# Block-aligned layout for the second layer's row table: block starts rounded to whole tiles, zero fill of tails and spare tiles, and a direct tile sequence in the pair phase

A Trainium2 kernel in raw Bass, reviewed for correctness before it was run.

## The reference

~~~python
import numpy as np
import jax
import jax.numpy as jnp
def _softmax(x, axis=-1):
    return jax.nn.softmax(x, axis=axis)
def _gelu(x):
    return jax.nn.gelu(x, approximate=True)
def _silu(x):
    return jax.nn.silu(x)
def _sigmoid(x):
    return jax.nn.sigmoid(x)
def _layernorm(x, axis=-1, eps=1e-05):
    m = jnp.mean(x, axis=axis, keepdims=True)
    v = jnp.var(x, axis=axis, keepdims=True)
    return (x - m) / jnp.sqrt(v + eps)
def _scatter_add(tgt, idx, src, axis=0):
    return tgt.at[idx].add(src)
def _segment_sum(src, seg, n):
    return jax.ops.segment_sum(src, seg, n)
kernel_name = 'mk_gnn_resnorm_d2_gnn_r8_28f723'
def setup_inputs(seed: int=0):
    np.random.seed(seed)
    _w = jnp.asarray
    def _rec_inputs():
        import jax
        import jax.numpy as jnp
        _gk = jax.random.key(seed)
        x = -0.000202 + 1 * jax.random.normal(jax.random.fold_in(_gk, 1), (6250, 128), jnp.float32)
        src = jax.random.randint(jax.random.fold_in(_gk, 2), (100000,), 0, 6250, jnp.int32)
        dst = jnp.minimum((6250 * jax.random.uniform(jax.random.fold_in(_gk, 3), (100000,)) ** 2.0).astype(jnp.int32), 49999)
        _o = jnp.argsort(dst, stable=True)
        src = src[_o]
        dst = dst[_o]
        edge_weight = jax.random.uniform(jax.random.fold_in(_gk, 12), (100000,), jnp.float32, 0.0, 0.999999)
        return (x, src, dst, edge_weight)
    x, src, dst, edge_weight = _rec_inputs()
    def _L0_gnn_setup():
        import jax, jax.numpy as jnp
        import numpy as np
        N_NODES = 6250
        N_EDGES = 100000
        D_IN = 128
        U = 128
        H = 128
        key = jax.random.key(seed)
        ks = jax.random.split(key, 8)
        s = lambda d: 1.0 / np.sqrt(d)
        x = jax.random.normal(ks[0], (N_NODES, D_IN), dtype=jnp.float32)
        edge_index = jax.random.randint(ks[1], (2, N_EDGES), 0, N_NODES, dtype=jnp.int64)
        W1 = jax.random.normal(ks[2], (D_IN, U), dtype=jnp.float32) * s(D_IN)
        b1 = jax.random.normal(ks[3], (U,), dtype=jnp.float32) * 0.01
        W2 = jax.random.normal(ks[4], (2 * U, H), dtype=jnp.float32) * s(2 * U)
        b2 = jax.random.normal(ks[5], (H,), dtype=jnp.float32) * 0.01
        W3 = jax.random.normal(ks[6], (H, H), dtype=jnp.float32) * s(H)
        b3 = jax.random.normal(ks[7], (H,), dtype=jnp.float32) * 0.01
        return {'x': x, 'edge_index': edge_index, 'W1': W1, 'b1': b1, 'W2': W2, 'b2': b2, 'W3': W3, 'b3': b3}
    _L0_gnn_all = _L0_gnn_setup()
    _L0_gnn_in = {k: v for k, v in _L0_gnn_all.items() if k in ('W1', 'b1', 'W2', 'b2', 'W3', 'b3')}
    del _L0_gnn_all
    def _L1_gnn_setup():
        import jax, jax.numpy as jnp
        import numpy as np
        N_NODES = 12500
        N_EDGES = 200000
        D_IN = 128
        D_OUT = 128
        key = jax.random.key(seed)
        k1, k2, k3, k4 = jax.random.split(key, 4)
        X = jax.random.normal(k1, (N_NODES, D_IN), dtype=jnp.float32)
        edge_index = jax.random.randint(k2, (2, N_EDGES), 0, N_NODES, dtype=jnp.int32)
        edge_values = jax.random.uniform(k3, (N_EDGES,), dtype=jnp.float32)
        W = jax.random.normal(k4, (D_OUT, D_IN), dtype=jnp.float32) * 0.01
        b = jnp.zeros((D_OUT,), dtype=jnp.float32)
        return {'X': X, 'edge_index': edge_index, 'edge_values': edge_values, 'W': W, 'b': b}
    _L1_gnn_all = _L1_gnn_setup()
    _L1_gnn_in = {k: v for k, v in _L1_gnn_all.items() if k in ('W', 'b')}
    del _L1_gnn_all
    return {'x': x, 'src': src, 'dst': dst, 'edge_weight': edge_weight, 'L0_gnn_W1': _L0_gnn_in['W1'], 'L0_gnn_b1': _L0_gnn_in['b1'], 'L0_gnn_W2': _L0_gnn_in['W2'], 'L0_gnn_b2': _L0_gnn_in['b2'], 'L0_gnn_W3': _L0_gnn_in['W3'], 'L0_gnn_b3': _L0_gnn_in['b3'], 'L1_gnn_W': _L1_gnn_in['W'], 'L1_gnn_b': _L1_gnn_in['b']}
def reference(x, src, dst, edge_weight, L0_gnn_W1, L0_gnn_b1, L0_gnn_W2, L0_gnn_b2, L0_gnn_W3, L0_gnn_b3, L1_gnn_W, L1_gnn_b):
    import jax
    import jax.numpy as jnp
    def _L0_gnn_ref(x, edge_index, W1, b1, W2, b2, W3, b3):
        import jax, jax.numpy as jnp
        import numpy as np
        N_NODES = 6250
        N_EDGES = 100000
        D_IN = 128
        U = 128
        H = 128
        h = x @ W1 + b1
        src = edge_index[0]
        dst = edge_index[1]
        h_i = h[dst]
        h_j = h[src]
        e = jnp.concatenate([h_i, h_j - h_i], axis=-1)
        m = jax.nn.relu(e @ W2 + b2)
        m = jax.nn.relu(m @ W3 + b3)
        out = jax.ops.segment_max(m, dst, num_segments=N_NODES)
        return jax.nn.relu(out)
    def _L1_gnn_ref(X, edge_index, edge_values, W, b):
        import jax, jax.numpy as jnp
        import numpy as np
        N_NODES = 12500
        N_EDGES = 200000
        D_IN = 128
        D_OUT = 128
        dst = edge_index[0]
        src = edge_index[1]
        msgs = edge_values[:, None] * X[src]
        AX = jax.ops.segment_sum(msgs, dst, num_segments=X.shape[0])
        return jnp.einsum('nd,od->no', AX, W) + b
    edge_index = jnp.stack([src, dst])
    x = _layernorm(x + _L0_gnn_ref(x, edge_index, L0_gnn_W1, L0_gnn_b1, L0_gnn_W2, L0_gnn_b2, L0_gnn_W3, L0_gnn_b3), axis=-1)
    x = _layernorm(x + _L1_gnn_ref(x, edge_index, edge_weight, L1_gnn_W, L1_gnn_b), axis=-1)
    return x
_drawn_inputs = setup_inputs
def setup_inputs(seed=0):
    import zlib
    import numpy as np
    out = dict(_drawn_inputs(seed))
    spreads = {'L1_gnn_b': (0.0, 0.1)}
    factors = {'L0_gnn_b1': 8.0, 'L0_gnn_b2': 8.0, 'L0_gnn_b3': 5.819}
    for name, (base, spread) in spreads.items():
        noise = np.random.default_rng([zlib.crc32(name.encode()), seed]).standard_normal(out[name].shape)
        drawn = base * np.exp(spread * noise) if base else spread * noise
        out[name] = jnp.asarray(drawn.astype(out[name].dtype))
    for name, factor in factors.items():
        out[name] = (out[name] * factor).astype(out[name].dtype)
    return out
~~~

## The kernel before

This version passed the check below.

Parts that the change does not touch are left out, as marked.

~~~python
import concourse.bass as bass
from concourse import mybir
from contextlib import ExitStack
P = 128
D = 128
N = 6250
E = 100000
H = -(-N // P)
NP = P * H
HX = -(-H // 4) * 4
GT = 4
GE = GT * P
TA = 2 * GT
PA = 98
T = PA * TA
EP = T * P
G = T // GT
UN = 4
IT = G // UN
RING = 3 * UN
RB = 6
AHEAD = 4
LATE = 2
ITR = G // RING
EPA = TA * P
LASTN = N - (H - 1) * P
LASTE = E - (PA - 1) * EPA
CH = 7
CN = CH * P
NORM = [8, 8, 8, 8, 8, 6, 3]
NC = len(NORM)
XL = 16
NBK = H
SL = 3
CK = 2
FR = P
K = T // CK
GK = GT // CK
SLOTS = SL * FR
KW = D + 1
RW = 400
NF = K
NPAIR = NF + NBK - 1
PU = 20
PL = 10
PS = 5
AHEAD = 4
RR = 3 * UN
RS = RR // GK
SLOT_STEPS = 3
SB = 4
ST = SB * GT
NV = 6
PERM_LAG = 6
PERM_STEPS = 4
RELS = 8192
ROUND = 12582912.0
THIRD = 1.0 / 3.0
NB = -(-H // GT)
LO = 64
WIDE = LO + NBK
SPLIT = 4
EPS = 1e-5
WEIGHTS, CONSTS = 6, 14
assert sum(NORM) == H and SPLIT * CH % GT == 0 and H == CH * CH and G % UN == 0 and NPAIR % PU == 0 and CK * P + (SL - 1) * NBK <= SL * FR and RR % (2 * GK) == 0 and G % SB == 0 and RING % SB == 0 and N < RELS and 0 < LASTE <= EPA and 0 < LASTN <= P
ALU = mybir.AluOpType
ACT = mybir.ActivationFunctionType
AX_X = mybir.AxisListType.X
# ... lines 69 to 71 left out
BF = mybir.dt.bfloat16
def gnn_kernel(nc, x, src, dst, edge_weight, W1, b1, W2, b2, W3, b3, WL, bL, out):
    ds = bass.ds
    IOA = bass.IndirectOffsetOnAxis
    with ExitStack() as ctx:
        def sb(name, shape, dt=F32):
            return ctx.enter_context(nc.sbuf_tensor(name, shape, dt))
        def psum(name, shape):
            return ctx.enter_context(nc.psum_tensor(name, shape, F32))
        def sem(name):
            return ctx.enter_context(nc.semaphore(name))
        def dram(name, shape, dt=F32):
            return nc.dram_tensor(name, shape, dt, kind="Internal").ap()
        q_tab = dram("q_tab", [NP, D])
        seg_tab = dram("seg_tab", [EP, D])
        p_tab = dram("p_tab", [HX * P, D])
        tab = dram("tab", [NF * P, RW])
        dst_tab = dram("dst_tab", [T, P])
        base_tab = dram("base_tab", [1, T], I32)
        seg_row_tab = dram("seg_row_tab", [G, 2, GE], U8)
        rel_tab = dram("rel_tab", [SL * K, P], U8)
        xw_tab = dram("xw_tab", [HX * P, D])
        ident = sb("ident", [P, P])
# ... lines 95 to 125 left out
        whole = sb("whole", [P, 3 * HX * D + 8 * EPA])
        x_sb, p_sb, q_sb = (whole[:, k * HX * D:(k + 1) * HX * D].rearrange("p (h d) -> p h d", d=D) for k in range(3))
        edge_part = [whole[0:PA, 3 * HX * D + k * EPA:3 * HX * D + (k + 1) * EPA] for k in range(8)]
        dst_i, src_i = (a.bitcast(I32) for a in edge_part[0:2])
        dst_f, cid, src_f, cont, w_a, rel = edge_part[2:]
        xw = whole[:, 3 * HX * D:4 * HX * D].rearrange("p (h d) -> p h d", d=D)
        node_row = whole[:, 3 * HX * D:3 * HX * D + NP]
        qg = whole[:, 3 * HX * D:3 * HX * D + RING * GE].rearrange("p (r t d) -> p r t d", t=GT, d=D)
        norm_cols = [slice(sum(NORM[:c]), sum(NORM[:c + 1])) for c in range(NC)]
        chunk_of = [c for c in range(NC) for _ in range(NORM[c])]
        prev_i = sb("prev_i", [PA, 1], I32)
        prev_f = sb("prev_f", [PA, 1])
        cid_off = sb("cid_off", [PA, 1])
# ... lines 139 to 187 left out
        lots, total, moved, passed = (whole[0:NBK, 3 * HX * D + k * NPAIR:3 * HX * D + k * NPAIR + (K, K, K, NPAIR)[k]] for k in range(4))
        begin = sb("begin", [NBK, 1])
        last_f = sb("last_f", [NBK, 1])
        last_i = sb("last_i", [NBK, 1], I32)
        turn = sb("turn", [NBK, 1])
        acc_at = sb("acc_at", [1, NPAIR], I32)
        tile_at = sb("tile_at", [1, NPAIR], I32)
        m1 = sb("m1", [P, 2, GE])
        slot_vals = sb("slot_vals", [P, SL * K, 2])
        slot_cols = slot_vals[:, :, :].rearrange("p k v -> p (k v)")
        run = sb("run", [P, 2, GE])
        run_e = sb("run_e", [P, UN, GT, D])
        l1 = lambda at, n: whole[:, at:at + n]
# ... lines 201 to 238 left out
        pq_banks = [t_ps, z_ps]
        tile_ps = [s_ps, t_ps, s_ps]
        edge_rows = [by_col(m1), slot_cols[:, 0:CH * D].rearrange("p (h d) -> p h d", d=D), by_col(run), spare_rows,
                     row_bc[:, :, :].rearrange("p a e -> p (a e)").bitcast(F32).rearrange("p (h d) -> p h d", d=D)]
        COUNT, MANY = GT * NBK, GT * NBK + GK * NBK
        firsts_bank, step_bank = s_ps[0:WIDE, 0, 0:K], s_ps[0:WIDE, 0, 0:K]
        begin_bank, passed_bank = s_ps[0:NBK, 1, 0:1], t_ps[:, 0, 0:NPAIR]
        fat_bank = [z_ps, t_ps, m1_ps]
        sum_bank = [a[:, k, 0:D] for a in (m1_ps, z_ps, t_ps) for k in range(2)][:PS]
        VALS = MANY + GK
        VG = GK * SL * NV
        vals_of = lambda s: s_ps[:, s, VALS:VALS + SB // 2 * VG]
        rel_banks = [z_ps[:, 0, :], z_ps[:, 1, :], m1_ps[:, 0, :]]
# ... lines 252 to 257 left out
        dve_own, counted = sem("dve_own"), sem("counted")
        sp_waited, act_waited = sem("sp_waited"), sem("act_waited")
        opens_done, cid_sum = sem("opens_done"), sem("cid_sum")
        tabs_ready, dst_st, tabs_st = sem("tabs_ready"), sem("dst_st"), sem("tabs_st")
# ... lines 262 to 273 left out
        p_ps, p_ev, p_st = map(sem, ("p_ps", "p_ev", "p_st"))
        blk_done, slot_ps, slot_step, slot_done, many_ev = map(sem, ("blk_done", "slot_ps", "slot_step", "slot_done", "many_ev"))
        first_done, occ_ps = sem("first_done"), sem("occ_ps")
        xw_st = sem("xw_st")
        lots_done, firsts_ps, sums_done, begin_ps, moved_done, step_ps, step_done = map(
            sem, ("lots_done", "firsts_ps", "sums_done", "begin_ps", "moved_done", "step_ps", "step_done"))
        turn_done, passed_ps, pairs_done, blocks_done = map(sem, ("turn_done", "passed_ps", "pairs_done", "blocks_done"))
        fat_zero = sem("fat_zero")
        q_ld = [sem(f"q_ld{s}") for s in range(RING)]
        oh_done, m1_done, relu1, z_done, relu2, run_done, t_done, run_ev = map(
            sem, ("oh_done", "m1_done", "relu1", "z_done", "relu2", "run_done", "t_done", "run_ev"))
        run_st = [sem(f"run_st{s}") for s in range(UN)]
        seg_ld = [sem(f"seg_ld{k}") for k in range(NC)]
# ... lines 287 to 290 left out
        rel_split, rel_ps, rel_rows_done, rel_st = map(sem, ("rel_split", "rel_ps", "rel_rows_done", "rel_st"))
        xw_ps, xw_even, xw_odd = map(sem, ("xw_ps", "xw_even", "xw_odd"))
        pick_done, later_done, keys_done = map(sem, ("pick_done", "later_done", "keys_done"))
        at_ps, at_ev, fat_ps, fat_ev = map(sem, ("at_ps", "at_ev", "fat_ps", "fat_ev"))
        fat_st = [sem(f"fat_st{s}") for s in range(RS)]
        pair_ld = row_ld + win_ld
        rows_numbered = sem("rows_numbered")
        node_hot_done, sum_ps, sum_done, out_done, out_st = map(sem, ("node_hot_done", "sum_ps", "sum_done", "out_done", "out_st"))
        def grp(i, r, n=UN):
            return n * i + r
        def i_of(i, r, n=UN):
            return n // UN * i + r // UN
        def runs(i, r, n=UN):
            return not isinstance(i, int) or 0 <= n * i + r < G
        def old(i, r, n=UN):
            return not isinstance(i, int) or n * i + r >= 0
        def turn_of(i, r):
# ... lines 308 to 317 left out
        def _(pool):
            nc.gpsimd.memset(ident[:], 0.0).then_inc(consts_a, 1)
            nc.gpsimd.memset(shift[:], 0.0).then_inc(consts_a, 1)
            nc.gpsimd.memset(corner[:], 0.0).then_inc(consts_a, 1)
# ... lines 322 to 324 left out
            kw = dict(allow_small_or_imprecise_dtypes=True)
            nc.gpsimd.iota(chunk_at[:], pattern=[[CN, CH]], base=0, channel_multiplier=0, **kw).then_inc(consts, 1)
            nc.gpsimd.iota(iota_n[:], pattern=[[1, CN]], base=0, channel_multiplier=0, **kw).then_inc(consts, 1)
            nc.gpsimd.iota(lasts[:, TA:TA + 1], pattern=[[0, 1]], base=0, channel_multiplier=TA, **kw).then_inc(consts, 1)
            nc.gpsimd.iota(node_id[:], pattern=[[P, H]], base=0, channel_multiplier=1, **kw).then_inc(consts, 1)
            nc.gpsimd.iota(iota_p[:], pattern=[[0, 1]], base=0, channel_multiplier=1, **kw).then_inc(consts, 1)
            nc.gpsimd.iota(iota_f[:], pattern=[[1, P]], base=0, channel_multiplier=0, **kw).then_inc(consts, 1)
            pool.wait_ge(consts_a, 6)
            nc.gpsimd.affine_select(out=ident[:], in_=ident[:], compare_op=ALU.not_equal, fill=1.0, base=0,
                                    pattern=[[-1, P]], channel_multiplier=1).then_inc(consts, 1)
# ... lines 335 to 344 left out
            nc.gpsimd.affine_select(out=corner[:], in_=corner[:], compare_op=ALU.not_equal, fill=1.0, base=1 - P,
                                    pattern=[[1, P]], channel_multiplier=P).then_inc(consts, 1)
            pool.wait_ge(consts, CONSTS - 1)
            nc.gpsimd.affine_select(out=diff[:], in_=ident[:], compare_op=ALU.not_equal, fill=-1.0, base=-1,
                                    pattern=[[1, P]], channel_multiplier=-1).then_inc(consts, 1)
            pool.wait_ge(wt_ld, 16 * WEIGHTS)
            nc.gpsimd.tensor_tensor(wpq[:, 0, :], w2[:, 0, :], w2[:, 1, :], ALU.subtract).then_inc(wpq_done, 1)
            nc.gpsimd.tensor_copy(wpq[:, 1, :], w2[:, 1, :]).then_inc(wpq_done, 1)
            pool.wait_ge(dst_st, 16)
            for c in range(CH):
                k = c % len(edge_rows)
                pool.wait_ge(tile_found, c + 1)
                if c >= len(edge_rows):
                    pool.wait_ge(counted, c - len(edge_rows) + 1)
                for h in range(CH):
                    pool.indirect_dma_start(edge_rows[k][:, h, :], None, dst_tab[:, :],
                                            IOA(ap=tile_i[:, c * CH + h:c * CH + h + 1], axis=0)).then_inc(tile_rows[k], 16)
            pool.wait_ge(q_st, 16 * (HX // GT))
            pool.wait_ge(p_ev, HX // GT)
            for g in range(G):
                if g >= AHEAD:
                    pool.wait_ge(m1_done, g - AHEAD + 1)
                for j in range(GT):
                    t = GT * g + j
                    pool.indirect_dma_start(qg[:, g % RING, j, :], None, q_tab[:, :], IOA(ap=src_ti[:, t:t + 1], axis=0)).then_inc(q_ld[g % RING], 16)
            for s in range(UN):
                pool.wait_ge(run_st[s], 16 * IT)
            pool.wait_ge(vals_ps, G)
            for h in range(H):
                pool.indirect_dma_start(rows[:, h, :], None, seg_tab[:, :],
                                        IOA(ap=end_i[:, h:h + 1], axis=0)).then_inc(seg_ld[chunk_of[h]], 16)
            pool.wait_ge(fat_zero, 1)
            for u in range(G // 2):
                if u + 1 < G // 2:
                    pool.wait_ge(fat_ps, 2 * GK * (u + 2))
                pool.wait_ge(at_ev, 2 * u + 2)
                pool.wait_ge(keys_done, 2 * u + 2)
                for k in range(2 * GK * u, 2 * GK * (u + 1)):
                    pool.wait_ge(fat_ev, k + 1)
                    pool.indirect_dma_start(tab[:, :], IOA(ap=row_at[0:FR, k:k + 1], axis=0), fat[0:FR, k % RR, :], None).then_inc(fat_st[k // GK % RS], 16)
        @block.sync
        def _(sp):
# ... lines 387 to 389 left out
            sp.dma_start(dst_i[0:cut, :], ev(dst)[0:cut, :]).then_inc(dst_ld, 16)
            sp.wait_ge(pads_set, 2)
            sp.dma_start(prev_i[1:PA, :], ev(dst)[:, EPA - 1:EPA], allow_slow_non_contiguous=True).then_inc(dst_ld, 16)
            sp.dma_start(dst_i[cut:PA - 1, :], ev(dst)[cut:PA - 1, :]).then_inc(dst_ld, 16)
            sp.dma_start(dst_i[PA - 1:PA, 0:LASTE], tail(dst)).then_inc(dst_ld, 16)
            sp.wait_ge(tabs_ready, 1)
            sp.dma_start(dst_tab.rearrange("(p k) e -> p (k e)", p=PA), dst_f[:, :]).then_inc(dst_st, 16)
            sp.wait_ge(pads_set, 4)
            for a, sbuf, s in ((src, src_i, src_ld), (edge_weight, w_a, w_ld)):
                sp.dma_start(sbuf[0:cut, :], ev(a)[0:cut, :]).then_inc(s, 16)
                sp.dma_start(sbuf[cut:PA - 1, :], ev(a)[cut:PA - 1, :]).then_inc(s, 16)
                sp.dma_start(sbuf[PA - 1:PA, 0:LASTE], tail(a)).then_inc(s, 16)
            sp.wait_ge(tabs_ready, 2)
            sp.dma_start(base_tab.rearrange("a (p k) -> p (a k)", p=PA), base_i[:, :], allow_slow_non_contiguous=True).then_inc(base_ld, 16)
            for a, sbuf in ((seg_row_tab[:, 0, :], rel_u8), (seg_row_tab[:, 1, :], cont_u8)):
                sp.dma_start(a.rearrange("(p q) e -> p q e", p=PA),
# ... lines 406 to 413 left out
            def rows0(g):
                sp.dma_start(row_bc[:, g % RB, :], seg_row_tab.rearrange("g a e -> g (a e)")[g:g + 1, :]
                             .to_broadcast([P, 2 * GE])).then_inc(row_ld[g % RB], 16)
            def rows1(g):
                sp.dma_start(row_bc[:, g % UN, 0:GK * SLOTS], rel_tab.rearrange("(g k) e -> g (k e)", k=GK * SL)[g:g + 1, :]
                             .to_broadcast([P, GK * SLOTS])).then_inc(row_ld[g % UN], 16)
            bases = {}
            def windows(table, g):
                if g % 2 == 0:
                    _, bases[0] = nc.values_load_multi_w_load_instructions(
                        base_row[0:1, GT * g:GT * (g + 2)], engines=bass.OrderedEngineSet([mybir.EngineType.SP]), min_val=0, max_val=NP,
                        skip_runtime_bounds_check_because="a count of segments opened before a tile is below the count of nodes")
                for j in range(GT):
                    sp.dma_start(win[:, g % UN, j, :], table[ds(bases[0][GT * (g % 2) + j], P), :]).then_inc(win_ld[g % UN], 16)
            sp.wait_ge(counted, CH)
            for r in range(RB):
# ... lines 430 to 437 left out
            for g in range(G + LATE):
                if g + UN < G:
                    sp.wait_ge(m1_done, g + 1)
                    sp.sem_inc(sp_waited, 1)
                    windows(p_tab, g + UN)
                if LATE <= g and g - LATE + RB < G:
                    sp.wait_ge(run_done, g - LATE + 1)
                    sp.sem_inc(sp_waited, 1)
                    rows0(g - LATE + RB)
            sp.wait_ge(rel_rows_done, len(rel_banks))
            full_rows = SL * K // P
            sp.dma_start(rel_tab[0:full_rows * P, :].rearrange("(j p) e -> p j e", p=P),
                         rel_rows[:, 0:full_rows * P].rearrange("p (j e) -> p j e", e=P)).then_inc(rel_st, 16)
            sp.dma_start(rel_tab[full_rows * P:SL * K, :], rel_rows[0:SL * K - full_rows * P, full_rows * P:(full_rows + 1) * P]).then_inc(rel_st, 16)
            sp.wait_ge(rel_st, 32)
            for r in range(UN):
                rows1(r)
            for b in range(HX // GT):
                sp.wait_ge((xw_even, xw_odd)[b % 2], b // 2 + 1)
                sp.dma_start(xw_tab.rearrange("(h p) d -> p h d", p=P)[:, b * GT:(b + 1) * GT, :], xw[:, b * GT:(b + 1) * GT, :]).then_inc(xw_st, 16)
            def chunks(g):
                if g % 4 == 0:
# ... lines 460 to 462 left out
                for c in range(GK):
                    sp.dma_start(win[:, g % UN, CK * c:CK * (c + 1), :], xw_tab[ds(bases[1][GK * (g % 4) + c], CK * P), :].rearrange("(j p) d -> p j d", p=P)
                                 ).then_inc(win_ld[g % UN], 16)
            sp.wait_ge(xw_st, 16 * (HX // GT))
            for g in range(UN):
                chunks(g)
            for u in range(-1, G // 2):
                if u >= 0 and u + 2 < G // 2:
                    sp.wait_ge(fat_ps, 2 * GK * (u + 1))
                    sp.sem_inc(sp_waited, 1)
                    for g in (2 * u + UN, 2 * u + UN + 1):
                        chunks(g)
                if u + 3 < G // 2:
                    sp.wait_ge(pick_done, 2 * (u + 1) + 2)
                    for g in (2 * u + UN + 2, 2 * u + UN + 3):
                        rows1(g)
            for s in range(RS):
                sp.wait_ge(fat_st[s], 16 * GK * len(range(s, G, RS)))
            def pair_rows(i, r):
                sp.wait_ge(sum_ps, grp(i, r - PL, PU) + 1)
                sp.sem_inc(sp_waited, 1)
                _, at = nc.values_load_multi_w_load_instructions(
                    tile_at[0:1, ds(grp(i, r, PU), 1)], engines=bass.OrderedEngineSet([mybir.EngineType.SP]), min_val=0, max_val=NF - 1,
                    skip_runtime_bounds_check_because="a pair's tile of rows is one of the table's")
                sp.dma_start(loaded[:, r % PL, :], tiles[ds(at[0], 1)].rearrange("a p w -> (a p) w")).then_inc(pair_ld[r % PL], 16)
            for r in range(0, PL, 2):
                _, first_at = nc.values_load_multi_w_load_instructions(
                    tile_at[0:1, r:r + 1], engines=bass.OrderedEngineSet([mybir.EngineType.SP]), min_val=0, max_val=NF - 1,
                    skip_runtime_bounds_check_because="a pair's tile of rows is one of the table's")
                sp.dma_start(loaded[:, r, :], tiles[ds(first_at[0], 1)].rearrange("a p w -> (a p) w")).then_inc(pair_ld[r], 16)
            for r in range(PL, PU, 2):
                pair_rows(0, r)
            with sp.Fori(1, NPAIR // PU) as i:
                for r in range(0, PU, 2):
                    pair_rows(i, r)
            for c, cols in enumerate(norm_cols):
                sp.wait_ge(out_done, c + 1)
# ... lines 500 to 504 left out
        def _(act):
# ... lines 506 to 509 left out
            load_x(0)
            for k, a in enumerate((b1, b2, b3)):
                act.dma_start(bias[:, k:k + 1], a.rearrange("(p a) -> p a", a=1)).then_inc(wt_ld, 16)
            act.wait_ge(dst_st, 16)
            for k in range(1, len(x_ld) - 1):
                load_x(k)
            act.wait_ge(pads_set, 5)
            act.dma_start(x_sb[0:LASTN, H - 1, :], x[(H - 1) * P:N, :]).then_inc(x_ld[-1], 16)
            act.dma_start(w3[:], W3).then_inc(late_ld, 16)
            act.dma_start(bl_bc[:], bL.rearrange("(a d) -> a d", a=1).to_broadcast([P, D])).then_inc(late_ld, 16)
            act.wait_ge(wT_ps, 2)
            nc.scalar.activation(wT[:, :, :], z_ps[:, 0, 0:2 * D].rearrange("p (k d) -> p k d", d=D), ACT.Copy).then_inc(wT_sb, 1)
            act.wait_ge(wf_ps, 1)
# ... lines 523 to 565 left out
            def run_copy(i, r):
                act.wait_ge(t_done, grp(i, r) + 1)
                if old(i, r - UN):
                    act.wait_ge(run_st[r % UN], 16 * i_of(i, r))
                nc.scalar.activation(run_e[:, r % UN, :, :], t_ps[:, r % 2, :].rearrange("p (t d) -> p t d", d=D), ACT.Copy).then_inc(run_ev, 1)
            def store(i, r):
                act.wait_ge(run_ev, grp(i, r) + 1)
                act.dma_start(seg_tab.rearrange("(g t e) d -> g e t d", e=P, t=GT)[ds(grp(i, r), 1)].rearrange("a e t d -> (a e) t d"),
                              run_e[:, r % UN, :, :]).then_inc(run_st[r % UN], 16)
            def many_copy(i, r):
                act.wait_ge(slot_done, grp(i, r) + 1)
                nc.scalar.activation(many[:, ds(GK * grp(i, r), GK)], s_ps[0:NBK, r % 2, MANY:MANY + GK], ACT.Copy).then_inc(many_ev, 1)
            def step0(i, r):
                for part, lag in ((relu_1, 2), (relu_2, 3), (run_copy, 4), (many_copy, 2), (store, 4)):
                    if runs(i, r - lag):
                        part(i, r - lag)
            for r in range(UN):
                step0(0, r)
            with act.Fori(1, IT) as i:
                for r in range(UN):
                    step0(i, r)
            for r in range(4):
                step0(IT, r)
            def roots(n, c):
                act.wait_ge(var_done, n * NC + c + 1)
                cols = norm_cols[c]
                nc.scalar.activation(std[:, cols], mv[:, cols, 1], ACT.Sqrt, bias=eps[:]).then_inc(std_done, 1)
            roots(0, 0)
# ... lines 594 to 602 left out
            def row_at_ev(i, r):
                act.wait_ge(at_ps, grp(i, r, RING) + 1)
                nc.scalar.activation(row_at[0:FR, ds(GK * grp(i, r, RING), GK)], s_ps[0:FR, r % 2, 0:GK], ACT.Identity, bias=iota_p[0:FR, :]).then_inc(at_ev, 1)
            def fat_copy(i, r):
                for c in range(GK):
# ... lines 608 to 623 left out
                    step1(i, r)
            for r in range(G - RING * ITR):
                step1(ITR, r)
            for s in range(RS):
                act.wait_ge(fat_st[s], 16 * GK * len(range(s, G, RS)))
            def pair_rows(i, r):
                act.wait_ge(sum_ps, grp(i, r - PL, PU) + 1)
                act.sem_inc(act_waited, 1)
                _, at = nc.values_load_multi_w_load_instructions(
                    tile_at[0:1, ds(grp(i, r, PU), 1)], engines=bass.OrderedEngineSet([mybir.EngineType.Activation]), min_val=0, max_val=NF - 1,
                    skip_runtime_bounds_check_because="a pair's tile of rows is one of the table's")
                act.dma_start(loaded[:, r % PL, :], tiles[ds(at[0], 1)].rearrange("a p w -> (a p) w")).then_inc(pair_ld[r % PL], 16)
            for r in range(1, PL, 2):
                _, first_at = nc.values_load_multi_w_load_instructions(
                    tile_at[0:1, r:r + 1], engines=bass.OrderedEngineSet([mybir.EngineType.Activation]), min_val=0, max_val=NF - 1,
                    skip_runtime_bounds_check_because="a pair's tile of rows is one of the table's")
                act.dma_start(loaded[:, r, :], tiles[ds(first_at[0], 1)].rearrange("a p w -> (a p) w")).then_inc(pair_ld[r], 16)
            for r in range(PL + 1, PU, 2):
                pair_rows(0, r)
            with act.Fori(1, NPAIR // PU) as i:
                for r in range(1, PU, 2):
                    pair_rows(i, r)
            for c, cols in enumerate(norm_cols):
                roots(1, c)
# ... lines 648 to 653 left out
        def _(dve):
# ... lines 655 to 659 left out
            V = nc.vector
            V.memset(prev_i[:], -1).then_inc(pads_set, 1)
            V.memset(dst_i[96:PA, LASTE:], N).then_inc(pads_set, 1)
            V.memset(src_i[96:PA, LASTE:], N).then_inc(pads_set, 1)
            V.memset(w_a[96:PA, LASTE:], 0.0).then_inc(pads_set, 1)
            V.memset(x_sb[:, H - 1:HX, :], 0.0).then_inc(pads_set, 1)
            V.memset(col_off_i[:, H:], 0)
            V.memset(ones_b[:], 1.0)
            V.memset(unit_b[:], 1.0 / P)
            V.memset(keep[:, :, 1:], 1.0)
            V.memset(keep[:, :, 0:1], 0.0)
            V.memset(rows3[:, :, 0:1], 0.0)
            link(V.memset(start[:, H:H + 1], 0.0))
# ... lines 673 to 680 left out
            def node_partition(c):
# ... lines 682 to 685 left out
                V.scalar_tensor_tensor(node_oh[0:PA, s, 0:CN], iota_n[0:PA, :], last_c[:, c:c + 1], above[0:PA, s, 0:CN],
                                       ALU.is_le, ALU.mult).then_inc(node_oh_done, 1)
            def node_tile(c):
                cols = slice(c * CH, (c + 1) * CH)
# ... lines 690 to 908 left out
            def scales(n, c):
                cols = norm_cols[c]
                dve.wait_ge(std_done, n * NC + c + 1)
                link(V.reciprocal(rstd[:, cols], std[:, cols]))
                V.scalar_tensor_tensor(shift_by[:, cols], mv[:, cols, 0], -1.0, rstd[:, cols], ALU.mult, ALU.mult).then_inc(rstd_done, 1)
            dve.wait_ge(m1_done, G)
            dve.wait_ge(t_done, G)
            dve.wait_ge(many_ev, G)
            link(V.tensor_scalar(many[:], many[:], 1.0, THIRD, ALU.add, ALU.mult))
            V.tensor_scalar(lots[:], many[:], ROUND, ROUND, ALU.add, ALU.subtract).then_inc(lots_done, 1)
            dve.wait_ge(lots_done, 1)
            one_hots(range(min(H, hot_late)))
            dve.wait_ge(firsts_ps, 1)
            V.tensor_copy(firsts[:], firsts_bank)
            link(V.tensor_scalar(moved[:], firsts_bank[0:NBK], -1.0, float(FR), ALU.mult, ALU.add))
            link(V.scalar_tensor_tensor(lots[:], moved[:], is_last[0:NBK, :], lots[:], ALU.mult, ALU.max))
            V.tensor_tensor_scan(total[:], lots[:], lots[:], 0.0, ALU.add, ALU.max).then_inc(sums_done, 1)
            link(V.tensor_tensor(moved[:], lots[:], firsts[0:NBK], ALU.add))
            dve.wait_ge(sums_done, 1)
            link(V.tensor_tensor(moved[:], total[:], moved[:], ALU.subtract))
            dve.wait_ge(begin_ps, 1)
            link(V.tensor_copy(begin[:], begin_bank))
            V.tensor_scalar(moved[:], moved[:], begin[:, :], None, ALU.add).then_inc(moved_done, 1)
            link(V.tensor_scalar(last_f[:], total[:, K - 1:K], begin[:, :], -1.0, ALU.add, ALU.add))
            link(V.tensor_scalar(last_i[:], last_f[:], 0.0, None, ALU.max))
            link(V.tensor_scalar(last_i[:], last_i[:], 7, None, ALU.logical_shift_right))
            link(V.tensor_copy(last_f[:], last_i[:]))
            link(V.tensor_tensor(turn[:], last_f[:], iota_p[0:NBK, :], ALU.add))
            V.tensor_scalar(passed[:], iota_n[0:NBK, 0:NPAIR], turn[:, :], None, ALU.is_gt).then_inc(turn_done, 1)
            dve.wait_ge(vals_in, 2 * G // SB)
            link(V.tensor_copy(comb_i[:], slot_vals[:, :, 0]))
            link(V.tensor_scalar(rel_i[:], comb_i[:], RELS.bit_length() - 1, None, ALU.logical_shift_right))
            V.tensor_copy(rel_f[:], rel_i[:]).then_inc(rel_split, 1)
            dve.wait_ge(rel_split, 1)
            V.scalar_tensor_tensor(slot_vals[:, :, 0], rel_f[:], -float(RELS), slot_vals[:, :, 0], ALU.mult, ALU.add).then_inc(rel_split, 1)
            dve.wait_ge(step_ps, 1)
            link(V.tensor_scalar(step_hi[:], step_bank, 1.0 / 256.0, ROUND, ALU.mult, ALU.add))
            link(V.tensor_scalar(step_hi[:], step_hi[:], ROUND, 256.0, ALU.subtract, ALU.mult))
            V.tensor_copy(step_b[0:LO, :], step_hi[0:LO])
            V.tensor_tensor(step_b[LO:WIDE, :], step_bank[LO:WIDE], step_hi[LO:WIDE], ALU.subtract).then_inc(step_done, 1)
            dve.wait_ge(passed_ps, 1)
            V.tensor_scalar(acc_at[:], passed_bank[0:1, :], float(P), None, ALU.mult)
            V.scalar_tensor_tensor(tile_at[:], passed_bank[0:1, :], -1.0, iota_n[0:1, 0:NPAIR], ALU.mult, ALU.add).then_inc(pairs_done, 1)
            for k, bank in enumerate(rel_banks):
                dve.wait_ge(rel_ps, k + 1)
                n = min(GE, -(-SL * K // P) * P - k * GE)
                V.tensor_copy(rel_rows[:, k * GE:k * GE + n], bank[:, 0:n]).then_inc(rel_rows_done, 1)
            for k in range(UN):
                dve.wait_ge(run_st[k], 16 * IT)
# ... lines 958 to 978 left out
            def later_blocks(i, r):
# ... lines 980 to 982 left out
                V.tensor_tensor(later[:, s, :, :], iota_f[0:WIDE, 0:FR].unsqueeze(1).to_broadcast([WIDE, GK, FR]),
                                firsts[:, ds(GK * grp(i, r, RING), GK)].unsqueeze(2).to_broadcast([WIDE, GK, FR]), ALU.is_ge).then_inc(later_done, 1)
            def keys(i, r):
                k = GK * r % RR
# ... lines 987 to 997 left out
            def bias_added(c):
                cols = norm_cols[c]
                V.tensor_tensor(acc[:, cols, :], acc[:, cols, :], bl_bc[:, :].unsqueeze(1).to_broadcast([P, NORM[c], D]), ALU.add).then_inc(res_done, 1)
            dve.wait_ge(placed, 2 * H)
            dve.wait_ge(late_ld, 32)
# ... lines 1003 to 1005 left out
                V.tensor_copy(xw[:, b * GT:(b + 1) * GT, :], by_block(place_ps[b % len(place_ps)])).then_inc(xw_odd, 1)
            dve.wait_ge(xw_ps, HX // GT)
            for r in range(RING):
                step1(0, r)
                if r < UN:
                    bias_added(r)
            dve.wait_ge(xw_st, 16 * (HX // GT))
            for c in range(CH):
                V.tensor_scalar(node_row[:, c * CN:(c + 1) * CN], iota_n[:], float(c * CN), None, ALU.add).then_inc(rows_numbered, 1)
            with dve.Fori(1, ITR) as i:
                for r in range(RING):
                    step1(i, r)
            for r in range(G - RING * ITR + LATE):
                step1(ITR, r)
            for c in range(UN, NC):
                bias_added(c)
            dve.wait_ge(res_done, NC)
            def pair_hot(i, r, at):
                dve.wait_ge(pair_ld[r % PL], PAIRS0[r % PL] + 16 * (PU // PL * i + r // PL + 1))
                if old(i, r - PS, PU):
                    dve.wait_ge(sum_ps, grp(i, r - PS, PU) + 1)
                V.tensor_tensor(node_hot[:, r % PS, :, :], node_row[:, ds(at, P)].unsqueeze(1).to_broadcast([P, SL, P]),
                                loaded[:, r % PL, 0:SL * KW].rearrange("p (q w) -> p q w", w=KW)[:, :, D:KW].to_broadcast([P, SL, P]),
                                ALU.is_equal).then_inc(node_hot_done, 1)
            def pair_add(i, r, at):
                dve.wait_ge(sum_ps, grp(i, r, PU) + 1)
                if old(i, r - 1, PU):
                    dve.wait_ge(sum_done, grp(i, r, PU))
                V.tensor_tensor(acc_cols[:, ds(at, D)], acc_cols[:, ds(at, D)], sum_bank[r % PS], ALU.add).then_inc(sum_done, 1)
            def blocks_at(first, n):
                _, at = nc.values_load_multi_w_load_instructions(
                    acc_at[0:1, ds(first, n)], engines=bass.OrderedEngineSet([mybir.EngineType.DVE]), min_val=0, max_val=(NBK - 1) * D,
                    skip_runtime_bounds_check_because="a pair's block of nodes is one of the 49")
                return at
            def pairs(i, ahead):
                at = blocks_at(PU * i, PU + ahead)
                for r in range(PU):
                    if r + AHEAD < PU + ahead:
                        pair_hot(i, r + AHEAD, at[r + AHEAD])
                    pair_add(i, r, at[r])
            dve.wait_ge(fat_ps, K)
            dve.wait_ge(rows_numbered, CH)
            first_at = blocks_at(0, AHEAD)
            for r in range(AHEAD):
                pair_hot(0, r, first_at[r])
            pairs(0, AHEAD)
            with dve.Fori(1, NPAIR // PU - 1) as i:
                pairs(i, AHEAD)
            pairs(NPAIR // PU - 1, 0)
            dve.wait_ge(sum_done, NPAIR)
            for c in range(NC + 1):
                if c >= 1:
# ... lines 1058 to 1061 left out
        def _(pe):
# ... lines 1063 to 1209 left out
            def second(i, r):
                s = r % 2
                pe.wait_ge(relu1, grp(i, r, RING) + 1)
                if old(i, r - 2, RING):
                    pe.wait_ge(run_done, grp(i, r - 2, RING) + 1)
                mm(z_ps[:, s, :], lhsT=w3[:], rhs=m1[:, s, :], start=True, stop=True).then_inc(z_done, 1)
            def by_edge(i, r):
                s = r % 2
# ... lines 1218 to 1232 left out
                    step0(i, r)
            for r in range(G - RING * ITR + PERM_LAG + 1):
                step0(ITR, r)
            pe.wait_ge(lots_done, 1)
            mm(firsts_bank, lhsT=after_w[:], rhs=lots[:], start=True, stop=True).then_inc(firsts_ps, 1)
            pe.wait_ge(sums_done, 1)
            mm(begin_bank, lhsT=after[0:NBK, 0:NBK], rhs=total[:, K - 1:K], start=True, stop=True).then_inc(begin_ps, 1)
            pe.wait_ge(moved_done, 1)
            mm(step_bank, lhsT=diff_w[:], rhs=moved[:], start=True, stop=True).then_inc(step_ps, 1)
            pe.wait_ge(turn_done, 1)
            pe.wait_ge(run_ev, G)
            mm(passed_bank, lhsT=ones[0:NBK, :], rhs=passed[:], start=True, stop=True).then_inc(passed_ps, 1)
            pe.wait_ge(rel_split, 1)
            for k, bank in enumerate(rel_banks):
                for a in range(k * GE, min((k + 1) * GE, SL * K), P):
                    n = min(P, SL * K - a)
                    last = nc.tensor.transpose(bank[0:n, a - k * GE:a - k * GE + P], rel_f[:, a:a + n], ident[:])
                last.then_inc(rel_ps, 1)
# ... lines 1251 to 1307 left out
_INS = ["x", "src", "dst", "edge_weight", "L0_gnn_W1", "L0_gnn_b1", "L0_gnn_W2", "L0_gnn_b2", "L0_gnn_W3", "L0_gnn_b3",
        "L1_gnn_W", "L1_gnn_b"]
def kernel(**inputs):
# ... lines 1311 to 1315 left out
    for name in _INS:
        a = np.ascontiguousarray(inputs[name])
        arrays[f"in_{name}_dram"] = a
        args.append(nc.dram_tensor(f"in_{name}_dram", a.shape, mybir.dt.from_np(a.dtype), kind="ExternalInput").ap())
    out = nc.dram_tensor("out_dram", (N, D), F32, kind="ExternalOutput").ap()
# ... lines 1321 to 1324 left out
~~~

## The change

The second layer's rows are packed so that every block of 128 nodes starts on a whole 128-row tile of `tab`. Each tile then belongs to one block, and pair t simply loads tile t. Node keys shrink to the low seven bits and are compared with `iota_f`, so `node_row`, `tile_at` and the per-pair address loads on SP and ACT go away. Rows that no chunk fills are zeroed beforehand: ACT clears the tiles past `NF` during the first edge loop, SP clears each block's last tile, and Pool waits for both before it scatters.

~~~diff
--- before.py
+++ after.py
@@ -84,9 +84,9 @@
             return nc.dram_tensor(name, shape, dt, kind="Internal").ap()
         q_tab = dram("q_tab", [NP, D])
         seg_tab = dram("seg_tab", [EP, D])
         p_tab = dram("p_tab", [HX * P, D])
-        tab = dram("tab", [NF * P, RW])
+        tab = dram("tab", [NPAIR * P, RW])
         dst_tab = dram("dst_tab", [T, P])
         base_tab = dram("base_tab", [1, T], I32)
         seg_row_tab = dram("seg_row_tab", [G, 2, GE], U8)
         rel_tab = dram("rel_tab", [SL * K, P], U8)
@@ -128,9 +128,8 @@
         edge_part = [whole[0:PA, 3 * HX * D + k * EPA:3 * HX * D + (k + 1) * EPA] for k in range(8)]
         dst_i, src_i = (a.bitcast(I32) for a in edge_part[0:2])
         dst_f, cid, src_f, cont, w_a, rel = edge_part[2:]
         xw = whole[:, 3 * HX * D:4 * HX * D].rearrange("p (h d) -> p h d", d=D)
-        node_row = whole[:, 3 * HX * D:3 * HX * D + NP]
         qg = whole[:, 3 * HX * D:3 * HX * D + RING * GE].rearrange("p (r t d) -> p r t d", t=GT, d=D)
         norm_cols = [slice(sum(NORM[:c]), sum(NORM[:c + 1])) for c in range(NC)]
         chunk_of = [c for c in range(NC) for _ in range(NORM[c])]
         prev_i = sb("prev_i", [PA, 1], I32)
@@ -190,9 +189,10 @@
         last_f = sb("last_f", [NBK, 1])
         last_i = sb("last_i", [NBK, 1], I32)
         turn = sb("turn", [NBK, 1])
         acc_at = sb("acc_at", [1, NPAIR], I32)
-        tile_at = sb("tile_at", [1, NPAIR], I32)
+        end_at = sb("end_at", [1, NBK], I32)
+        zeros = sb("zeros", [P, RW])
         m1 = sb("m1", [P, 2, GE])
         slot_vals = sb("slot_vals", [P, SL * K, 2])
         slot_cols = slot_vals[:, :, :].rearrange("p k v -> p (k v)")
         run = sb("run", [P, 2, GE])
@@ -241,9 +241,9 @@
         edge_rows = [by_col(m1), slot_cols[:, 0:CH * D].rearrange("p (h d) -> p h d", d=D), by_col(run), spare_rows,
                      row_bc[:, :, :].rearrange("p a e -> p (a e)").bitcast(F32).rearrange("p (h d) -> p h d", d=D)]
         COUNT, MANY = GT * NBK, GT * NBK + GK * NBK
         firsts_bank, step_bank = s_ps[0:WIDE, 0, 0:K], s_ps[0:WIDE, 0, 0:K]
-        begin_bank, passed_bank = s_ps[0:NBK, 1, 0:1], t_ps[:, 0, 0:NPAIR]
+        begin_bank, passed_bank, end_bank = s_ps[0:NBK, 1, 0:1], t_ps[:, 0, 0:NPAIR], t_ps[0:1, 0, NPAIR:NPAIR + NBK]
         fat_bank = [z_ps, t_ps, m1_ps]
         sum_bank = [a[:, k, 0:D] for a in (m1_ps, z_ps, t_ps) for k in range(2)][:PS]
         VALS = MANY + GK
         VG = GK * SL * NV
@@ -276,9 +276,9 @@
         first_done, occ_ps = sem("first_done"), sem("occ_ps")
         xw_st = sem("xw_st")
         lots_done, firsts_ps, sums_done, begin_ps, moved_done, step_ps, step_done = map(
             sem, ("lots_done", "firsts_ps", "sums_done", "begin_ps", "moved_done", "step_ps", "step_done"))
-        turn_done, passed_ps, pairs_done, blocks_done = map(sem, ("turn_done", "passed_ps", "pairs_done", "blocks_done"))
+        turn_done, passed_ps, pairs_done, zero_st = map(sem, ("turn_done", "passed_ps", "pairs_done", "zero_st"))
         fat_zero = sem("fat_zero")
         q_ld = [sem(f"q_ld{s}") for s in range(RING)]
         oh_done, m1_done, relu1, z_done, relu2, run_done, t_done, run_ev = map(
             sem, ("oh_done", "m1_done", "relu1", "z_done", "relu2", "run_done", "t_done", "run_ev"))
@@ -293,9 +293,8 @@
         pick_done, later_done, keys_done = map(sem, ("pick_done", "later_done", "keys_done"))
         at_ps, at_ev, fat_ps, fat_ev = map(sem, ("at_ps", "at_ev", "fat_ps", "fat_ev"))
         fat_st = [sem(f"fat_st{s}") for s in range(RS)]
         pair_ld = row_ld + win_ld
-        rows_numbered = sem("rows_numbered")
         node_hot_done, sum_ps, sum_done, out_done, out_st = map(sem, ("node_hot_done", "sum_ps", "sum_done", "out_done", "out_st"))
         def grp(i, r, n=UN):
             return n * i + r
         def i_of(i, r, n=UN):
@@ -373,8 +372,9 @@
             for h in range(H):
                 pool.indirect_dma_start(rows[:, h, :], None, seg_tab[:, :],
                                         IOA(ap=end_i[:, h:h + 1], axis=0)).then_inc(seg_ld[chunk_of[h]], 16)
             pool.wait_ge(fat_zero, 1)
+            pool.wait_ge(zero_st, 16 * (NPAIR - NF + NBK))
             for u in range(G // 2):
                 if u + 1 < G // 2:
                     pool.wait_ge(fat_ps, 2 * GK * (u + 2))
                 pool.wait_ge(at_ev, 2 * u + 2)
@@ -448,8 +448,14 @@
             full_rows = SL * K // P
             sp.dma_start(rel_tab[0:full_rows * P, :].rearrange("(j p) e -> p j e", p=P),
                          rel_rows[:, 0:full_rows * P].rearrange("p (j e) -> p j e", e=P)).then_inc(rel_st, 16)
             sp.dma_start(rel_tab[full_rows * P:SL * K, :], rel_rows[0:SL * K - full_rows * P, full_rows * P:(full_rows + 1) * P]).then_inc(rel_st, 16)
+            for b in range(NBK):
+                if b % CH == 0:
+                    _, ends = nc.values_load_multi_w_load_instructions(
+                        end_at[0:1, b:b + CH], engines=bass.OrderedEngineSet([mybir.EngineType.SP]), min_val=0, max_val=NPAIR - 1,
+                        skip_runtime_bounds_check_because="a block's last tile is one of the table's")
+                sp.dma_start(tiles[ds(ends[b % CH], 1)].rearrange("a p w -> (a p) w"), zeros[:, :]).then_inc(zero_st, 16)
             sp.wait_ge(rel_st, 32)
             for r in range(UN):
                 rows1(r)
             for b in range(HX // GT):
@@ -478,20 +484,13 @@
                         rows1(g)
             for s in range(RS):
                 sp.wait_ge(fat_st[s], 16 * GK * len(range(s, G, RS)))
             def pair_rows(i, r):
-                sp.wait_ge(sum_ps, grp(i, r - PL, PU) + 1)
-                sp.sem_inc(sp_waited, 1)
-                _, at = nc.values_load_multi_w_load_instructions(
-                    tile_at[0:1, ds(grp(i, r, PU), 1)], engines=bass.OrderedEngineSet([mybir.EngineType.SP]), min_val=0, max_val=NF - 1,
-                    skip_runtime_bounds_check_because="a pair's tile of rows is one of the table's")
-                sp.dma_start(loaded[:, r % PL, :], tiles[ds(at[0], 1)].rearrange("a p w -> (a p) w")).then_inc(pair_ld[r % PL], 16)
-            for r in range(0, PL, 2):
-                _, first_at = nc.values_load_multi_w_load_instructions(
-                    tile_at[0:1, r:r + 1], engines=bass.OrderedEngineSet([mybir.EngineType.SP]), min_val=0, max_val=NF - 1,
-                    skip_runtime_bounds_check_because="a pair's tile of rows is one of the table's")
-                sp.dma_start(loaded[:, r, :], tiles[ds(first_at[0], 1)].rearrange("a p w -> (a p) w")).then_inc(pair_ld[r], 16)
-            for r in range(PL, PU, 2):
+                if old(i, r - PL, PU):
+                    sp.wait_ge(sum_ps, grp(i, r - PL, PU) + 1)
+                    sp.sem_inc(sp_waited, 1)
+                sp.dma_start(loaded[:, r % PL, :], tiles[ds(grp(i, r, PU), 1)].rearrange("a p w -> (a p) w")).then_inc(pair_ld[r % PL], 16)
+            for r in range(0, PU, 2):
                 pair_rows(0, r)
             with sp.Fori(1, NPAIR // PU) as i:
                 for r in range(0, PU, 2):
                     pair_rows(i, r)
@@ -512,9 +511,9 @@
                 act.dma_start(bias[:, k:k + 1], a.rearrange("(p a) -> p a", a=1)).then_inc(wt_ld, 16)
             act.wait_ge(dst_st, 16)
             for k in range(1, len(x_ld) - 1):
                 load_x(k)
-            act.wait_ge(pads_set, 5)
+            act.wait_ge(pads_set, 6)
             act.dma_start(x_sb[0:LASTN, H - 1, :], x[(H - 1) * P:N, :]).then_inc(x_ld[-1], 16)
             act.dma_start(w3[:], W3).then_inc(late_ld, 16)
             act.dma_start(bl_bc[:], bL.rearrange("(a d) -> a d", a=1).to_broadcast([P, D])).then_inc(late_ld, 16)
             act.wait_ge(wT_ps, 2)
@@ -583,8 +582,9 @@
                 step0(0, r)
             with act.Fori(1, IT) as i:
                 for r in range(UN):
                     step0(i, r)
+                act.dma_start(tiles[ds(i + (NF - 1), 1)].rearrange("a p w -> (a p) w"), zeros[:, :]).then_inc(zero_st, 16)
             for r in range(4):
                 step0(IT, r)
             def roots(n, c):
                 act.wait_ge(var_done, n * NC + c + 1)
@@ -626,20 +626,13 @@
                 step1(ITR, r)
             for s in range(RS):
                 act.wait_ge(fat_st[s], 16 * GK * len(range(s, G, RS)))
             def pair_rows(i, r):
-                act.wait_ge(sum_ps, grp(i, r - PL, PU) + 1)
-                act.sem_inc(act_waited, 1)
-                _, at = nc.values_load_multi_w_load_instructions(
-                    tile_at[0:1, ds(grp(i, r, PU), 1)], engines=bass.OrderedEngineSet([mybir.EngineType.Activation]), min_val=0, max_val=NF - 1,
-                    skip_runtime_bounds_check_because="a pair's tile of rows is one of the table's")
-                act.dma_start(loaded[:, r % PL, :], tiles[ds(at[0], 1)].rearrange("a p w -> (a p) w")).then_inc(pair_ld[r % PL], 16)
-            for r in range(1, PL, 2):
-                _, first_at = nc.values_load_multi_w_load_instructions(
-                    tile_at[0:1, r:r + 1], engines=bass.OrderedEngineSet([mybir.EngineType.Activation]), min_val=0, max_val=NF - 1,
-                    skip_runtime_bounds_check_because="a pair's tile of rows is one of the table's")
-                act.dma_start(loaded[:, r, :], tiles[ds(first_at[0], 1)].rearrange("a p w -> (a p) w")).then_inc(pair_ld[r], 16)
-            for r in range(PL + 1, PU, 2):
+                if old(i, r - PL, PU):
+                    act.wait_ge(sum_ps, grp(i, r - PL, PU) + 1)
+                    act.sem_inc(act_waited, 1)
+                act.dma_start(loaded[:, r % PL, :], tiles[ds(grp(i, r, PU), 1)].rearrange("a p w -> (a p) w")).then_inc(pair_ld[r % PL], 16)
+            for r in range(1, PU, 2):
                 pair_rows(0, r)
             with act.Fori(1, NPAIR // PU) as i:
                 for r in range(1, PU, 2):
                     pair_rows(i, r)
@@ -662,8 +655,9 @@
             V.memset(dst_i[96:PA, LASTE:], N).then_inc(pads_set, 1)
             V.memset(src_i[96:PA, LASTE:], N).then_inc(pads_set, 1)
             V.memset(w_a[96:PA, LASTE:], 0.0).then_inc(pads_set, 1)
             V.memset(x_sb[:, H - 1:HX, :], 0.0).then_inc(pads_set, 1)
+            V.memset(zeros[:], 0.0).then_inc(pads_set, 1)
             V.memset(col_off_i[:, H:], 0)
             V.memset(ones_b[:], 1.0)
             V.memset(unit_b[:], 1.0 / P)
             V.memset(keep[:, :, 1:], 1.0)
@@ -921,35 +915,37 @@
             dve.wait_ge(firsts_ps, 1)
             V.tensor_copy(firsts[:], firsts_bank)
             link(V.tensor_scalar(moved[:], firsts_bank[0:NBK], -1.0, float(FR), ALU.mult, ALU.add))
             link(V.scalar_tensor_tensor(lots[:], moved[:], is_last[0:NBK, :], lots[:], ALU.mult, ALU.max))
-            V.tensor_tensor_scan(total[:], lots[:], lots[:], 0.0, ALU.add, ALU.max).then_inc(sums_done, 1)
+            link(V.tensor_tensor_scan(total[:], lots[:], lots[:], 0.0, ALU.add, ALU.max))
+            link(V.tensor_scalar(last_f[:], total[:, K - 1:K], float(FR - 1), None, ALU.add))
+            link(V.tensor_copy(last_i[:], last_f[:]))
+            link(V.tensor_scalar(last_i[:], last_i[:], 7, None, ALU.logical_shift_right))
+            V.tensor_copy(last_f[:], last_i[:]).then_inc(sums_done, 1)
             link(V.tensor_tensor(moved[:], lots[:], firsts[0:NBK], ALU.add))
             dve.wait_ge(sums_done, 1)
             link(V.tensor_tensor(moved[:], total[:], moved[:], ALU.subtract))
             dve.wait_ge(begin_ps, 1)
-            link(V.tensor_copy(begin[:], begin_bank))
+            link(V.tensor_scalar(begin[:], begin_bank, float(FR), None, ALU.mult))
             V.tensor_scalar(moved[:], moved[:], begin[:, :], None, ALU.add).then_inc(moved_done, 1)
-            link(V.tensor_scalar(last_f[:], total[:, K - 1:K], begin[:, :], -1.0, ALU.add, ALU.add))
-            link(V.tensor_scalar(last_i[:], last_f[:], 0.0, None, ALU.max))
-            link(V.tensor_scalar(last_i[:], last_i[:], 7, None, ALU.logical_shift_right))
-            link(V.tensor_copy(last_f[:], last_i[:]))
-            link(V.tensor_tensor(turn[:], last_f[:], iota_p[0:NBK, :], ALU.add))
-            V.tensor_scalar(passed[:], iota_n[0:NBK, 0:NPAIR], turn[:, :], None, ALU.is_gt).then_inc(turn_done, 1)
+            V.tensor_tensor(turn[:], begin_bank, last_f[:], ALU.add).then_inc(turn_done, 1)
+            dve.wait_ge(turn_done, 1)
+            V.tensor_scalar(passed[:], iota_n[0:NBK, 0:NPAIR], turn[:, :], None, ALU.is_ge).then_inc(turn_done, 1)
             dve.wait_ge(vals_in, 2 * G // SB)
             link(V.tensor_copy(comb_i[:], slot_vals[:, :, 0]))
             link(V.tensor_scalar(rel_i[:], comb_i[:], RELS.bit_length() - 1, None, ALU.logical_shift_right))
             V.tensor_copy(rel_f[:], rel_i[:]).then_inc(rel_split, 1)
             dve.wait_ge(rel_split, 1)
-            V.scalar_tensor_tensor(slot_vals[:, :, 0], rel_f[:], -float(RELS), slot_vals[:, :, 0], ALU.mult, ALU.add).then_inc(rel_split, 1)
+            link(V.tensor_scalar(comb_i[:], comb_i[:], P - 1, None, ALU.bitwise_and))
+            V.tensor_copy(slot_vals[:, :, 0], comb_i[:]).then_inc(rel_split, 1)
             dve.wait_ge(step_ps, 1)
             link(V.tensor_scalar(step_hi[:], step_bank, 1.0 / 256.0, ROUND, ALU.mult, ALU.add))
             link(V.tensor_scalar(step_hi[:], step_hi[:], ROUND, 256.0, ALU.subtract, ALU.mult))
             V.tensor_copy(step_b[0:LO, :], step_hi[0:LO])
             V.tensor_tensor(step_b[LO:WIDE, :], step_bank[LO:WIDE], step_hi[LO:WIDE], ALU.subtract).then_inc(step_done, 1)
             dve.wait_ge(passed_ps, 1)
-            V.tensor_scalar(acc_at[:], passed_bank[0:1, :], float(P), None, ALU.mult)
-            V.scalar_tensor_tensor(tile_at[:], passed_bank[0:1, :], -1.0, iota_n[0:1, 0:NPAIR], ALU.mult, ALU.add).then_inc(pairs_done, 1)
+            V.tensor_scalar(acc_at[:], passed_bank[0:1, :], float(NBK - 1), float(P), ALU.min, ALU.mult)
+            V.tensor_scalar(end_at[:], end_bank, -1.0, 0.0, ALU.add, ALU.max).then_inc(pairs_done, 1)
             for k, bank in enumerate(rel_banks):
                 dve.wait_ge(rel_ps, k + 1)
                 n = min(GE, -(-SL * K // P) * P - k * GE)
                 V.tensor_copy(rel_rows[:, k * GE:k * GE + n], bank[:, 0:n]).then_inc(rel_rows_done, 1)
@@ -1008,24 +1004,21 @@
             for r in range(RING):
                 step1(0, r)
                 if r < UN:
                     bias_added(r)
-            dve.wait_ge(xw_st, 16 * (HX // GT))
-            for c in range(CH):
-                V.tensor_scalar(node_row[:, c * CN:(c + 1) * CN], iota_n[:], float(c * CN), None, ALU.add).then_inc(rows_numbered, 1)
             with dve.Fori(1, ITR) as i:
                 for r in range(RING):
                     step1(i, r)
             for r in range(G - RING * ITR + LATE):
                 step1(ITR, r)
             for c in range(UN, NC):
                 bias_added(c)
             dve.wait_ge(res_done, NC)
-            def pair_hot(i, r, at):
+            def pair_hot(i, r):
                 dve.wait_ge(pair_ld[r % PL], PAIRS0[r % PL] + 16 * (PU // PL * i + r // PL + 1))
                 if old(i, r - PS, PU):
                     dve.wait_ge(sum_ps, grp(i, r - PS, PU) + 1)
-                V.tensor_tensor(node_hot[:, r % PS, :, :], node_row[:, ds(at, P)].unsqueeze(1).to_broadcast([P, SL, P]),
+                V.tensor_tensor(node_hot[:, r % PS, :, :], iota_f[:, :].unsqueeze(1).to_broadcast([P, SL, P]),
                                 loaded[:, r % PL, 0:SL * KW].rearrange("p (q w) -> p q w", w=KW)[:, :, D:KW].to_broadcast([P, SL, P]),
                                 ALU.is_equal).then_inc(node_hot_done, 1)
             def pair_add(i, r, at):
                 dve.wait_ge(sum_ps, grp(i, r, PU) + 1)
@@ -1037,18 +1030,16 @@
                     acc_at[0:1, ds(first, n)], engines=bass.OrderedEngineSet([mybir.EngineType.DVE]), min_val=0, max_val=(NBK - 1) * D,
                     skip_runtime_bounds_check_because="a pair's block of nodes is one of the 49")
                 return at
             def pairs(i, ahead):
-                at = blocks_at(PU * i, PU + ahead)
+                at = blocks_at(PU * i, PU)
                 for r in range(PU):
                     if r + AHEAD < PU + ahead:
-                        pair_hot(i, r + AHEAD, at[r + AHEAD])
+                        pair_hot(i, r + AHEAD)
                     pair_add(i, r, at[r])
             dve.wait_ge(fat_ps, K)
-            dve.wait_ge(rows_numbered, CH)
-            first_at = blocks_at(0, AHEAD)
             for r in range(AHEAD):
-                pair_hot(0, r, first_at[r])
+                pair_hot(0, r)
             pairs(0, AHEAD)
             with dve.Fori(1, NPAIR // PU - 1) as i:
                 pairs(i, AHEAD)
             pairs(NPAIR // PU - 1, 0)
@@ -1235,13 +1226,14 @@
                 step0(ITR, r)
             pe.wait_ge(lots_done, 1)
             mm(firsts_bank, lhsT=after_w[:], rhs=lots[:], start=True, stop=True).then_inc(firsts_ps, 1)
             pe.wait_ge(sums_done, 1)
-            mm(begin_bank, lhsT=after[0:NBK, 0:NBK], rhs=total[:, K - 1:K], start=True, stop=True).then_inc(begin_ps, 1)
+            mm(begin_bank, lhsT=after[0:NBK, 0:NBK], rhs=last_f[:], start=True, stop=True).then_inc(begin_ps, 1)
             pe.wait_ge(moved_done, 1)
             mm(step_bank, lhsT=diff_w[:], rhs=moved[:], start=True, stop=True).then_inc(step_ps, 1)
-            pe.wait_ge(turn_done, 1)
+            pe.wait_ge(turn_done, 2)
             pe.wait_ge(run_ev, G)
+            mm(end_bank, lhsT=turn[:], rhs=ident[0:NBK, 0:NBK], start=True, stop=True)
             mm(passed_bank, lhsT=ones[0:NBK, :], rhs=passed[:], start=True, stop=True).then_inc(passed_ps, 1)
             pe.wait_ge(rel_split, 1)
             for k, bank in enumerate(rel_banks):
                 for a in range(k * GE, min((k + 1) * GE, SL * K), P):
~~~

## The check

The check is the build for the chip, then a run in the instruction-level simulator with its race detector on. The run must end, and the outputs must be finite and agree with the reference within bounds. The ways it can end:

A. it passes
B. a data race: two accesses to the same memory (SBUF, PSUM or DRAM) that nothing orders, a PSUM bank conflict among them
C. a semaphore race: a wait that different increments can meet, or an increment or clear that is not ordered with a wait and can change what the wait sees
D. deadlock or hang: instructions wait on each other for ever, whether the build finds the cycle, the simulator stops, or the run times out
E. NaN or inf turns up in an output or on the way
F. wrong values: finite, but they differ from the reference by more than the check allows
G. a read of memory that was never written or still holds another tile's data, or an access out of bounds
H. the build refuses the kernel: no space, an operand or instruction that the hardware rules do not allow, or a check of the builder such as low-precision accumulation
I. the chip stops the program with an error

## The review, before the run

Sizes: T=784, K=NF=392, NBK=49, NPAIR=440, PU=20, PL=10, IT=49.

**Layout.** `last_f` becomes ceil(total/128). `begin_bank` holds the exclusive tile sum and `begin` is that times 128. `turn` is the exclusive end tile. `passed` (`is_ge`) summed over blocks gives the tile's block, clamped to 48 for spare tiles. The last block absorbs each chunk's leftover rows, so totals sum to exactly 392·128. Aligned tiles number at most 440, so the table is large enough.

**Numerics.** Positions stay below 56320, so the multiple-of-256 part has a multiplier of at most 220 and is exact in bf16. `comb & 127` equals node mod 128 because RELS is a multiple of 128. Padding edges (node 6250) get key 106 in block 48 with weight 0. Zeroed rows have key 0 and value 0. Safe.

**DVE chain.** The scan, `last_f`, `last_i` and shift are linked, and `sums_done` now rides on the final `last_f` copy that PE reads. `turn` is followed by a wait on `turn_done` 1 before `passed`, and PE waits for 2. Safe.

**PSUM.** `end_bank` is columns 440–488 of `t_ps` bank 0, beside `passed_bank` at 0–439. The second `start=True` clears bits but not data, as the Trainium skill's PSUM page states. PE waits `run_ev` G before both matmuls, and DVE reads after `passed_ps`. `begin_bank` is in `s_ps` bank 1, while the step matmul writes bank 0. Safe.

**`end_at` read by SP.** It is written before the `rel_rows` copies on the same in-order engine, and SP has waited `rel_rows_done` 3. The old code already relies on that order for `step_b`. Safe.

**`zeros`.** It is the sixth `pads_set` increment and ACT waits for 6. SP is ordered through much later DVE increments. SBUF grows by about 36 bytes net, since `tile_at` frees 1760. Low risk.

**Dropped waits.** The `xw_st` wait on DVE only guarded `node_row`. The `acc_at` register loads still follow `dve.wait_ge(res_done, NC)`, a later DVE increment.

**Pair loads.** `old(i, r - PL, PU)` reproduces the earlier wait and `sp_waited`/`act_waited` counts. Tiles run 0–439. The loads follow the `fat_st` waits, and those scatters follow Pool's `zero_st` wait.

**`zero_st` count.** ACT issues i=1..48, which is 48 stores, and SP issues 49. Pool waits 16·(440−392+49)=16·97, so the count is right and only the complete sum meets it.

**Destinations of the zero stores: the least trusted place.** ACT writes `tiles[ds(i + (NF - 1), 1)]`, which is tiles 392 to 439. SP writes `tiles[ds(ends[b % CH], 1)]`, with end = max(turn−1, 0) and no upper clamp at NF−1.

A chunk has 256 random nodes, so about 5.24 fall in a full block, which needs about 2.08 rows of three slots. Over 392 chunks that is about 815 rows, or 7 tiles. Forty-eight such blocks take about 336 tiles. The last block takes the other 11,000 or so rows, about 87 tiles. Its end is therefore near tile 422, inside ACT's range. In general the sum of ceilings exceeds 392 whenever any block total is not a multiple of 128, so the last block's end is then always at least 392.

Tile 422 is therefore written by an ACT DMA at i≈31 and again by an SP DMA at b=48. The only completion signal of either is `zero_st`, and its only wait is Pool's, after both. SP waits for `rel_rows_done`, which shows that ACT issued its store but not that it landed. The DMA page of the Trainium skill says the completion semaphore is the only ordering between DMAs. Both write zeros, so values cannot go wrong, but the two writes to the same DRAM bytes are unordered. A happens-before detector should report them. The other 48 block ends are distinct and below 392.

What remains for passing is a detector that ignores write-write overlap between DRAM stores on two queues.

A 0.24, B 0.64, C 0.02, D 0.02, E 0.01, F 0.02, G 0.02, H 0.03, I 0.00

Forecast: B.

## The result

The version passed the check. It also gave the right result on a Trainium2 chip.

## Why

The code holds because every overwritten range is ordered before the write that must win. The one real overlap of two zero fills also has a route that orders it. No run with a part left out is shown, so only the whole is known to pass.

**The two zero fills.** ACT runs `tiles[ds(i + (NF - 1), 1)]` for i = 1 to 48, which covers tiles 392 to 439. SP writes the last tile of each of 49 blocks. By the row arithmetic, the last block ends near tile 422. That tile gets an ACT store at i = 31 and a SP store at b = 48, both zeros.

`zero_st` does not order these two stores, but later stores on ACT's own queue can. In trip 32, after the zero store of trip 31, ACT issues the four `run_e` stores, which increment `run_st`. In trip 33 `run_copy` executes `act.wait_ge(run_st[r % UN], 16 * i_of(i, r))`. There `i_of(33, r - 4)` is 32, so the wait needs the stores of trip 32.

ACT's zero store and the `run_e` stores have 128 partitions outermost. By the Trainium skill's DMA page such a DMA uses all 16 engines. Each engine's increment is a strongly ordered write that lands after every earlier write of that engine. The full `run_st` count therefore also covers the zero store in front of it.

From there the order reaches SP in five steps:
- ACT increments `run_ev` after that wait.
- PE waits `pe.wait_ge(run_ev, G)` before `passed_ps`.
- DVE waits for `passed_ps` and writes `end_at`.
- DVE then copies `rel_rows`, incrementing `rel_rows_done`.
- SP waits `sp.wait_ge(rel_rows_done, len(rel_banks))` before its zero stores.

The cover reaches as far as i = 47, tile 438, whose following stores are awaited in the steps after the loop. In the lines shown, only tile 439 has no such wait before SP, and the estimated end is well short of it. A change that put the zero stores on a queue without later awaited stores could lose this order.

**Zeros before data.** The scatter must land after both fills. Pool executes `pool.wait_ge(zero_st, 16 * (NPAIR - NF + NBK))`, that is 16·97, and there are 48 + 49 stores. A smaller count could let a late zero store erase scattered rows; a larger one would never be met.

**Rows left unwritten.** The pair loop reads all 440 tiles. Each block's rows are contiguous from a tile boundary, so only its last tile can be partly filled, and SP clears that tile before the scatter. Tiles beyond the last block are cleared by ACT. With 49 blocks each wasting less than one tile and 392 tiles of rows, the total is at most 440, which is the new size of `tab`.

**Block and key.** `passed` now uses `ALU.is_ge` against the exclusive end, and `float(NBK - 1), float(P), ALU.min, ALU.mult` keeps spare tiles on block 48. A zeroed row has key 0 and value 0, so adding it changes nothing. `P - 1, None, ALU.bitwise_and` gives the node within its block because RELS is a multiple of 128.

**PSUM.** `end_bank` and `passed_bank` use disjoint columns of one bank. The second `start=True` clears bits only, and DVE reads after `passed_ps`.

**Not settled.** The race detector's rules are not shown. It may follow the route above, or treat such DRAM writes in another way. Tile 422 is an estimate from the input distribution; the lines that build `many` and `is_last` are left out.

## On a chip

The simulator pass alone leaves open whether the two zero stores land in order through the queue, but both write zeros and Pool waits for the full `zero_st` count before scattering, so the values do not depend on it; this rests on the code and on the skill's DMA page for what a full count means. The version did give the right result on a Trainium2 chip, which does not test an input whose last block ends at tile 439 (not run).

## The review in hindsight

The review found the real overlap but drew the wrong conclusion. By the DMA page, the step that failed is: "SP waits for `rel_rows_done`, which shows that ACT issued its store but not that it landed." The sentence before it, that the only wait on `zero_st` is Pool's, is right. The review went on to assume that no other semaphore could cover ACT's zero store, and did not follow the stores issued behind it on the same queue.

The code shows them. `store` follows on ACT with `run_st`, and `run_copy` waits `act.wait_ge(run_st[r % UN], 16 * i_of(i, r))`. With i≈31, a number the review had worked out itself, that wait falls two trips later, long before `run_ev` reaches G. The review read the DMA page as allowing order only through a DMA's own semaphore. The page also says that an increment lands after every earlier write of its engine.

Its other steps, including the 97-store count, the PSUM columns and the key arithmetic, agree with the result.

## What to carry to other kernels

When two DMAs write the same DRAM bytes, look beyond their own semaphore: a later DMA on the same issuing queue, spread over the same engines and awaited in full, may cover earlier writes too. In a new kernel, wait on the first DMA's own semaphore before issuing the second, as the DMA page advises. Work out the trip in which that wait falls and follow it to the second writer. For DMAs issued from sync or scalar (HWDGE), check how many engines each one uses, since by the skill's DMA page a later one on fewer engines proves nothing about the others. Where a fill precedes a scatter, count all fills over all trips against the scatter's wait.
